# A change to a kernel

A Trainium2 kernel in raw Bass. Each change is traced through the code before it is run; then its result is given, and at the end why.

## The inputs

From the reference program:

~~~python
kernel_name = 'mk_gnn_resnorm_d4_gnn_r32_61b624'
~~~

The reference program's inputs, by name, type and shape:

~~~text
x: float32 [3125, 64]
src: int32 [100000]
dst: int32 [100000]
edge_attr_64: float32 [100000, 64]
edge_type_8: int32 [100000]
L0_gnn_W_self: float32 [64, 64]
L0_gnn_b_self: float32 [64]
L0_gnn_W: float32 [8, 64, 64]
L0_gnn_att_src: float32 [8, 64]
L0_gnn_att_dst: float32 [8, 64]
L0_gnn_bias: float32 [8, 64]
L1_gnn_weight1: float32 [64, 64]
L1_gnn_weight2: float32 [64, 64]
L2_gnn_W_msg: float32 [3, 64, 64]
L2_gnn_W_self: float32 [3, 64, 64]
L2_gnn_b: float32 [3, 64]
L3_gnn_u: float32 [16, 32]
L3_gnn_W1: float32 [128, 128]
L3_gnn_b1: float32 [128]
L3_gnn_W2: float32 [128, 128]
L3_gnn_b2: float32 [128]
L3_gnn_Wa: float32 [128, 224]
L3_gnn_ba: float32 [128]
L3_gnn_Wb: float32 [64, 128]
L3_gnn_bb: float32 [64]
~~~

## The kernel

This version passes the check below. Parts that the changes do not touch are left out, as marked.

~~~python
from contextlib import ExitStack
import concourse.bass as bass
from concourse import mybir
from concourse.alu_op_type import AluOpType as ALU
ACT = mybir.ActivationFunctionType
AX = mybir.AxisListType.X
F32 = mybir.dt.float32
BF16 = mybir.dt.bfloat16
F16 = mybir.dt.float16
I32 = mybir.dt.int32
U32 = mybir.dt.uint32
P = 128
N = 3125
E = 100000
D = 64
R = 8
H = 128
DU = 32
NT = -(-N // P)
NP = NT * P
PAD_NODE = -(-N // 16) * 16
EC = -(-E // P)
EP = EC * P
GN = P // R
NG = PAD_NODE // GN + 1
GW = 208
B = 8
NB0 = -(-((E + (NG - 1) * (P - 1)) // P + -(-(EP - E) // P)) // (2 * B)) * 2
NB3 = -(-(EC + NT + 1) // (2 * B)) * 2
NV = P * B
CR = (EP + P) // (20 * P) * P
MW = 7
RW = MW + D
TW = D + 2
UNIT = 4 * P
Q2 = (EP + NT * (UNIT - 1)) // UNIT
HR = 144
# ... lines 38 to 45 stand in the diff
CW = 512
DC = -(-NP // CW)
RING = 6
LONG = 4 * RING
AW = NT * GN
SW = AW + NT
SLOTS = NB0 * B + 1
PG = NP // GN
CG = CW // GN
HELD = 4
WHOLE = (NB0 - RING) // LONG
AHEAD = 1
# ... lines 58 to 64 stand in the diff
    def __init__(self, eng, sem):
        self.eng, self.sem, self.n = eng, sem, 0
    def __call__(self, ins):
        self.n += 1
        ins.then_inc(self.sem, 1)
        self.eng.wait_ge(self.sem, self.n)
        return self.n
# ... lines 72 to 82 left out
def edge_keys(nc, k):
    with Stage(nc) as c:
        def sb(name, shape, dt=F32):
            return c.enter_context(nc.sbuf_tensor(name, shape, dt))
        def sem(name):
            return c.semaphore(name)
# ... lines 89 to 101 left out
        rec = sb("rec", [P, EC, MW])
        pair = sb("pair", [P, P])
        fold = sb("fold", [P, 16])
        count = sb("count", [16, 16])
# ... lines 106 to 108 left out
        folded = c.enter_context(nc.psum_tensor("folded", [P, 512], F32))
        loaded, key_step, hot_ready, hist_ready = sem("loaded"), sem("key_step"), sem("hot_ready"), sem("hist_ready")
# ... lines 111 to 123 left out
        ones = sb("ones", [P, GW])
        scrap = sb("scrap", [P, GW])
# ... lines 126 to 394 left out
        def sb(name, shape, dt=F32):
            return c.enter_context(nc.sbuf_tensor(name, shape, dt))
        def sem(name):
            return c.semaphore(name)
# ... lines 399 to 405 left out
        none = sb("none", [P, SW], F16)
# ... lines 407 to 476 left out
        def sb(name, shape, dt=F32):
            return c.enter_context(nc.sbuf_tensor(f"gr_{name}", shape, dt))
        def sem(name):
            return c.semaphore(f"gr_{name}")
        iota_group = sb("iota_group", [P, GW])
        below = sb("below", [P, P], BF16)
        ones = sb("ones", [P, P], BF16)
# ... lines 484 to 486 left out
        scrap = sb("scrap", [P, GW])
        place = sb("place", [P, 1])
        place_i = sb("place_i", [P, 1], U32)
        rec = sb("rec", [P, RW])
        before = c.enter_context(nc.psum_tensor("gr_before", [P, CW], F32))
        column = c.enter_context(nc.psum_tensor("gr_column", [P, CW], F32))
        copied, masks_ready, step_sem, hot_ready = sem("copied"), sem("masks_ready"), sem("step"), sem("hot_ready")
        counted, place_ready, loaded, placed = sem("counted"), sem("place_ready"), sem("loaded"), sem("placed")
        passed, skipped, tail_copied = sem("passed"), sem("skipped"), sem("tail_copied")
# ... lines 496 to 550 left out
            def body(j, first):
                ch.wait()
                v.tensor_tensor(hot[:], k.group_f[:, bass.ds(j, 1)].to_broadcast([P, GW]), iota_group[:],
                                ALU.is_equal).then_inc(hot_ready, 1)
                dve.wait_ge(counted, j + 1)
                ch.step(v.tensor_tensor(places[:], before[:, 0:GW], next_place[:], ALU.add))
                ch(v.scalar_tensor_tensor(scrap[:], places[:], 1.0, hot[:], ALU.mult, ALU.mult, accum_out=place[:]))
                ch.step(v.tensor_tensor(next_place[:], column[:, 0:GW], next_place[:], ALU.add))
                if not first:
                    dve.wait_ge(placed, j * 32)
                v.tensor_copy(place_i[:], place[:]).then_inc(place_ready, 1)
# ... lines 562 to 573 left out
        self.eng, self.sem, self.base, self.n = eng, sem, 0, 0
# ... lines 575 to 581 left out
    def step(self, ins):
        self(ins)
        self.wait()
class Turn:
    def __init__(self, o, it=None):
        self.o, self.it = o, it
    def __call__(self, per, more=0):
# ... lines 589 to 607 left out
def attention(nc, k):
    with Stage(nc) as c:
        def sb(name, shape, dt=F32):
            return c.enter_context(nc.sbuf_tensor(f"at_{name}", shape, dt))
        def ps(name, shape, dt=F32):
            return c.enter_context(nc.psum_tensor(name, shape, dt))
        def sem(name):
            return c.semaphore(f"at_{name}")
        rec = sb("rec_s", [P, RING, B, MW])
# ... lines 617 to 622 left out
        count = sb("count_s", [P, 2, B + 1, SW], F16)
        hit = sb("hit", [P, 2, B, P])
        hit_t = sb("hit_t", [P, 2, B, P], BF16)
        run = sb("run", [P, 2, B, 2])
# ... lines 627 to 638 left out
        sums = ps("sums_ps", [P, 2, CW])
# ... lines 640 to 644 left out
        hot_ready, far_ready, masked_ready, top_ready = (sem("hot_ready"), sem("far_ready"), sem("masked_ready"),
                                                            sem("top_ready"))
# ... lines 647 to 655 left out
        iota_ready, run_start, passed = sem("iota_ready"), sem("run_start"), sem("passed")
# ... lines 657 to 681 left out
            def step(n):
                if n.has(4):
                    load(n, 4)
                if n.it is not None and n.o % RING == 0:
                    records(n.it * A_LOOP + (n.o // RING - 1), CR)
# ... lines 687 to 696 left out
            def step(n):
                if not n.has(0):
                    return
                s = n.o % RING
                pool.wait_ge(rec_loaded[s], (n.round(0) + 1) * (16 * B))
                if n.after(RING):
                    pool.wait_ge(hw_ready, n(1, 1 - RING))
                pool.sem_inc(passed, 1)
                for u in range(B):
                    if n.after(LEAD):
                        pool.wait_ge(near_ready, n(B, u + 1 - LEAD * B))
                        pool.sem_inc(passed, 1)
                    pool.indirect_dma_start(hs[:, s, u, :], None, k.table,
                                            bass.IndirectOffsetOnAxis(rec[:, s, u, 0:1].bitcast(U32), 0)
                                            ).then_inc(gathered[s], 16)
# ... lines 712 to 826 left out
            def step(n):
                if n.has(1):
                    carries(n, 1)
                    pe.wait_ge(hot_ready, n(1, 2))
                    counts(n, 1, 0)
                if n.has(-2):
                    gather_sums(n, -2, 0)
                if n.has(1):
                    counts(n, 1, 1)
                if n.has(-2):
                    gather_sums(n, -2, 1)
                if n.has(1):
                    counts(n, 1, 2)
                    scores(n, 1, 0)
                    counts(n, 1, 3)
                    scores(n, 1, 1)
                    counts(n, 1, 4)
                if n.has(0):
                    picks(n, 0)
                if n.has(1):
                    counts(n, 1, 5)
                if n.has(0):
                    picks(n, 1)
                if n.has(1):
                    counts(n, 1, 6)
                    counts(n, 1, 7)
            turns(pe, -1, step)
        @block.vector
        def _(dve):
# ... lines 856 to 866 left out
            def step(n):
# ... lines 868 to 944 left out
                if past:
                    groups = nc.values_load_multi_w_load_instructions(
                        k.att_row[0:1, 1, bass.ds(n(B, -2 * B), B)], engines=[mybir.EngineType.DVE],
                        min_val=0, max_val=NG, skip_runtime_bounds_check_because="clamped to the spare group")[1]
# ... lines 949 to 964 left out
            v.memset(count[:, :, 0:B, AW:SW], 0.0).then_inc(run_start, 1)
# ... lines 966 to 972 left out
def finish_attention(nc, k):
    with Stage(nc) as c:
        def sb(name, shape, dt=F32):
            return c.enter_context(nc.sbuf_tensor(name, shape, dt))
        def sem(name):
            return c.semaphore(name)
        inv = sb("inv", [P, NG - 1])
        by_group = sb("by_group", [GN, NT, 8, D])
        summed = sb("att_summed", [P, NT, D])
# ... lines 982 to 992 stand in the diff
# ... lines 993 to 995 left out
        per = 8
        halves = ((0, 13), (13, NT))
        @block.sync
        def _(sp):
            sp.wait_ge(cleared, 1)
            for i, (a, b) in enumerate(halves):
                sp.wait_ge(group_copied, b)
                for j in range(8 if i == 0 else 4):
                    sp.dma_start(summed[j * GN:(j + 1) * GN, a:b, :], by_group[:, a:b, j, :]).then_inc(moved[i], 16)
        @block.vector
        def _(dve):
            v = nc.vector
            step = Steps(dve, fin_step)
            v.memset(by_group[:, NT - 1], 0.0).then_inc(cleared, 1)
            step(v.reciprocal(inv[:], k.acc[:, 0:groups, D]))
            for t in range(NT):
                a, b = t * per, min(t * per + per, groups)
                v.tensor_tensor(k.acc[:, a:b, 0:D], k.acc[:, a:b, 0:D],
# ... lines 1014 to 1036 stand in the diff
        @block.tensor
# ... lines 1038 to 1047 left out
        def _(act):
            act.wait_ge(cleared, 1)
# ... lines 1050 to 1058 left out
def layernorm(nc, k, name, x_t=None, ahead=()):
    with Stage(nc) as c:
        def sb(n, shape, dt=F32):
            return c.enter_context(nc.sbuf_tensor(f"{name}_{n}", shape, dt))
        def sem(n):
            return c.semaphore(f"{name}_{n}")
# ... lines 1065 to 1068 left out
        turned = c.enter_context(nc.psum_tensor(f"{name}_turned", [P, 7, CW], F32))
        ln_step, var_ready, std_ready, normed, turned_ready = (sem("step"), sem("var_ready"), sem("std_ready"),
                                                               sem("normed"), sem("turned_ready"))
# ... lines 1072 to 1122 left out
def load_chunk(nc, k, eng, kind, q, odd):
    for g in range(8 * odd, groups_of_chunk(q), 16):
        a = q * CG + g + 8
        _, at = nc.values_load_multi_w_load_instructions(
# ... lines 1127 to 1131 left out
def neighbour_sum(nc, k, layer, order):
# ... lines 1133 to 1135 left out
    fresh, taken = (AHEAD, 0) if degree else (HELD, HELD)
    with Stage(nc) as c:
        def sb(n, shape, dt=F32):
            return c.enter_context(nc.sbuf_tensor(f"{name}_{n}", shape, dt))
        def sem(n):
            return c.semaphore(f"{name}_{n}")
        S = 5
        M = D + 1 if degree else D
# ... lines 1144 to 1146 left out
        total = c.enter_context(nc.psum_tensor(f"{name}_total", [P, 6, CW], F32))
# ... lines 1148 to 1153 left out
        used, v_ready, summed, copied, folded = sem("used"), sem("v_ready"), sem("summed"), sem("copied"), sem("folded")
        upper_ready, lower_ready, fold_ready = sem("upper_ready"), sem("lower_ready"), sem("fold_ready")
        step_sem, deg_asked, root_ready = sem("step"), sem("deg_asked"), sem("root_ready")
# ... lines 1157 to 1163 left out
        due = {}
# ... lines 1165 to 1369 left out
def degree_layer(nc, k):
    with Stage(nc) as c:
        def sb(n, shape, dt=F32):
            return c.enter_context(nc.sbuf_tensor(f"deg_{n}", shape, dt))
        def sem(n):
            return c.semaphore(f"deg_{n}")
        M = D + 1
# ... lines 1377 to 1381 left out
        turned = c.enter_context(nc.psum_tensor("deg_turned", [P, 7, CW], F32))
        zeroed, loaded, turned_ready, inner_ready = sem("zeroed"), sem("loaded"), sem("turned"), sem("inner_ready")
# ... lines 1384 to 1441 left out
def message_layers(nc, k, orders):
    with Stage(nc) as c:
        def sb(n, shape, dt=F32):
            return c.enter_context(nc.sbuf_tensor(f"msg_{n}", shape, dt))
        def sem(n):
            return c.semaphore(f"msg_{n}")
        L, S = 3, 5
# ... lines 1449 to 1457 left out
        total = c.enter_context(nc.psum_tensor("msg_total", [P, 3, CW], F32))
        prod = c.enter_context(nc.psum_tensor("msg_prod", [P, 2, CW], F32))
        turned = c.enter_context(nc.psum_tensor("msg_turned", [P, 2, CW], F32))
# ... lines 1461 to 1463 left out
        w_loaded, step_sem, first_ready, summed = sem("w_loaded"), sem("step"), sem("first_ready"), sem("summed")
# ... lines 1465 to 1469 left out
        due = {}
# ... lines 1471 to 1731 left out
        def sb(n, shape, dt=F32):
            return c.enter_context(nc.sbuf_tensor(f"et_{n}", shape, dt))
        def sem(n):
            return c.semaphore(f"et_{n}")
# ... lines 1736 to 1746 left out
        ps = c.enter_context(nc.psum_tensor("et_ps", [P, 7, CW], F32))
        row_loaded, w1a_loaded, loaded, step_sem = sem("row_loaded"), sem("w1a_loaded"), sem("loaded"), sem("step")
# ... lines 1749 to 1862 left out
def load_records(nc, k, sp, first, s):
    _, offs = nc.values_load_multi_w_load_instructions(
        k.visit_row[0:1, 0, bass.ds(first, B)], engines=[mybir.EngineType.SP],
        min_val=0, max_val=EP, skip_runtime_bounds_check_because="clamped to the table's end")
# ... lines 1867 to 1869 left out
def edge_loop(nc, k):
    with Stage(nc) as c:
        def sb(n, shape, dt=F32):
            return c.enter_context(nc.sbuf_tensor(f"el_{n}", shape, dt))
        def ps(n, shape, dt=F32):
            return c.enter_context(nc.psum_tensor(f"el_{n}", shape, dt))
        def sem(n):
            return c.semaphore(f"el_{n}")
        rec, pair, rec_loaded = k.el_rec, k.el_pair, k.el_loaded
# ... lines 1879 to 1891 left out
        run = sb("run", [P, NT])
# ... lines 1893 to 1896 left out
        ea_t = sb("ea_t", [D, 2, CW])
        h1 = sb("h1", [P, 2, CW])
        rows = sb("rows", [P, 4, 4, HR])
        miss_t = ps("miss_t", [P, B, P], BF16)
        ea_ps = ps("ea_ps", [P, 2, CW])
# ... lines 1902 to 1907 stand in the diff
        own_ready, rank_ready, first_ready, idx_ready, low_ready = (sem("own_ready"), sem("rank_ready"), sem("first_ready"),
                                                                    sem("idx_ready"), sem("low_ready"))
        ea_ready, ea_copied, constants, rows_clear = sem("ea_ready"), sem("ea_copied"), sem("constants"), sem("rows_clear")
        h1_ready, h1_done, h2_ready, rows_ready, passed = (sem("h1_ready"), sem("h1_done"), sem("h2_ready"),
# ... lines 1912 to 1922 stand in the diff
            j, r = (2 * o + h) % 4, (2 * o + h) // 4
# ... lines 1924 to 1930 stand in the diff
                    sp.wait_ge(ends_ready, it * EB + (o + 1 - RECS))
                    sp.sem_inc(passed, 1)
# ... lines 1933 to 1942 stand in the diff
                    for h in range(2):
                        j = (2 * o + h) % 4
                        pool.wait_ge(rows_ready, it * (4 * EB) + (4 * o + 2 * h + 2))
                        pool.sem_inc(passed, 1)
                        for u in range(4):
                            pool.indirect_dma_start(k.edge_rows,
                                                    bass.IndirectOffsetOnAxis(idx[:, o % RECS, 4 * h + u:4 * h + u + 1], 0),
                                                    rows[:, j, u, :], None).then_inc(scattered[j], 16)
# ... lines 1951 to 1956 stand in the diff
        @block.tensor
        def _(pe):
            def turn_ends(it, o, start):
                m, s = it * EB + o, o % 2
# ... lines 1961 to 1975 left out
            def turn_features(it, o, h, start):
                q, r = quads(it, o, h), o % RECS
                if h == 0:
                    pe.wait_ge(rec_loaded[r], it * (32 * B * EB // RECS) + (32 * B * (o // RECS) + 32 * B))
                if not start:
                    pe.wait_ge(ea_copied, q - 1)
                pe.sem_inc(passed, 1)
                for u in range(4):
                    t = pe.transpose(ea_ps[0:D, h, u * P:(u + 1) * P], rec[:, r, 4 * h + u, :], k.ident[:])
                t.then_inc(ea_ready, 1)
            def tiles_of(it, o):
                return nc.values_load_multi_w_load_instructions(
                    k.visit_row[0:1, 1, bass.ds(it * (EB * B) + o * B, B)], engines=[mybir.EngineType.PE],
                    min_val=0, max_val=NT, skip_runtime_bounds_check_because="clamped to the spare tile")[1]
            def product1(it, o, h, tiles, start):
                q, s = quads(it, o, h), o % 2
                pe.wait_ge(ea_copied, q + 1)
                pe.wait_ge(hit_t_ready, it * EB + (o + 1))
# ... lines 1994 to 2002 left out
            def product2(it, o, h, start):
# ... lines 2004 to 2008 left out
                for u in range(4):
# ... lines 2010 to 2016 stand in the diff
                    ranks(0, 0, True)
                    turn_features(0, 0, 0, True)
                    turn_features(0, 0, 1, True)
                    product1(0, 0, 0, now, True)
                for o in range(EB):
                    more = not (last and o == EB - 1)
                    start = first and o == 0
                    if more:
                        turn_ends(it, o + 1, False)
# ... lines 2026 to 2036 stand in the diff
        def _(act):
            a = nc.scalar
            def masks(it, o, start):
                m = it * EB + o
# ... lines 2041 to 2044 left out
            def features(it, o, h, start):
                q = quads(it, o, h)
                act.wait_ge(ea_ready, q + 1)
                if not start:
                    act.wait_ge(h1_ready, q - 1)
                a.copy(ea_t[:, h, :], ea_ps[0:D, h, :]).then_inc(ea_copied, 1)
            def relu1(it, o, h, start):
                q = quads(it, o, h)
                act.wait_ge(h1_ready, q + 1)
                if not start:
                    act.wait_ge(h2_ready, q - 1)
                a.activation(h1[:, h, :], h1_ps[:], ACT.Relu, bias=k.b1[:, 0:1]).then_inc(h1_done, 1)
            def relu2(it, o, h, start):
                q, j = quads(it, o, h), (2 * o + h) % 4
                act.wait_ge(low_ready, it * EB + (o + 1))
                if not start:
                    act.wait_ge(*spent(it, o - 2, h))
                a.copy(rows[:, j, :, H:H + 1], src_low[:, o % RECS, 4 * h:4 * h + 4].unsqueeze(2)).then_inc(rows_ready, 1)
# ... lines 2063 to 2069 stand in the diff
                    features(0, 0, 1, True)
                    relu1(0, 0, 0, True)
                    act.wait_ge(rows_clear, 1)
                for o in range(EB):
                    more = not (last and o == EB - 1)
                    start = first and o == 0
                    if more:
                        masks(it, o + 1, start)
                        features(it, o + 1, 0, False)
                    relu1(it, o, 1, start)
                    relu2(it, o, 0, first and o < 2)
                    if more:
# ... lines 2082 to 2087 stand in the diff
            v = nc.vector
            ch = Chain(dve, step_sem)
            def ends_of(it, o, start):
                m, s, r = it * EB + o, o % 2, o % RECS
                dve.wait_ge(rec_loaded[r], it * (32 * B * EB // RECS) + (32 * B * (o // RECS) + 32 * B))
# ... lines 2093 to 2098 left out
                v.tensor_tensor(miss[:, s], near[:, s].unsqueeze(2).to_broadcast([P, B, P]),
                                k.iota_row[:].unsqueeze(1).to_broadcast([P, B, P]), ALU.not_equal).then_inc(miss_ready, 1)
# ... lines 2101 to 2115 left out
            def places_of(it, o, first):
                m, s, r = it * EB + o, o % 2, o % RECS
                dve.wait_ge(rank_ready, m + 1)
                v.tensor_tensor(first_place[:, s], rank_ps[:, 0, :], run[:], ALU.add).then_inc(first_ready, 1)
                dve.wait_ge(first_ready, m * 2 + 1)
                v.tensor_tensor(run[:], run[:], rank_ps[:, 1, :], ALU.add).then_inc(first_ready, 1)
# ... lines 2122 to 2124 left out
                ch.step(v.scalar_tensor_tensor(aside[:, s], valid[:, s], 0.0, k.junk[:, s * B:s * B + B], ALU.is_equal,
                                               ALU.mult))
                if not (first and o < RECS):
                    for h in range(2):
# ... lines 2129 to 2140 stand in the diff
            ch.wait()
# ... lines 2142 to 2156 stand in the diff
            return c.enter_context(nc.sbuf_tensor(f"ts_{n}", shape, dt))
        def sem(n):
            return c.semaphore(f"ts_{n}")
        rows = sb("rows", [P, LOADS, 4, HR])
# ... lines 2161 to 2177 stand in the diff
            body(0, True)
            with eng.Fori(1, LAPS) as it:
                body(it, False)
# ... lines 2181 to 2184 left out
        def _(act):
            loads(act, mybir.EngineType.Activation, 1)
        @block.tensor
        def _(pe):
            def body(it, first):
# ... lines 2190 to 2196 stand in the diff
                    m.then_inc(summed, 1)
            body(0, True)
            with pe.Fori(1, LAPS) as it:
                body(it, False)
        @block.vector
# ... lines 2202 to 2210 stand in the diff
                dve.wait_ge(summed, it * LAP + (o + 1))
                if not first:
                    dve.wait_ge(added, it * LAP + o)
                at = k.sums[:, bass.ds(tile, 1), :].rearrange("p t h -> p (t h)")
# ... lines 2215 to 2235 stand in the diff
            return c.enter_context(nc.sbuf_tensor(f"nu_{n}", shape, dt))
        def sem(n):
            return c.semaphore(f"nu_{n}")
# ... lines 2239 to 2250 left out
        ps = c.enter_context(nc.psum_tensor("nu_ps", [P, 7, CW], F32))
# ... lines 2252 to 2262 left out
        def _(sp):
            for dst, src in ((wa_u, k.wa_u), (u0, k.u0), (ba, k.ba), (wa_x, k.wa_x)):
                sp.dma_start(dst[:], src).then_inc(w_loaded, 16)
            for g, (t0, t1) in enumerate(T):
                sp.wait_ge(normed, g + 1)
                full = min(t1, N // P)
# ... lines 2269 to 2391 left out
def gnn_stack_kernel(nc, x_rows, x_cols, src, dst, edge_type, edge_attr, w_cat, w_t, att_src, att_dst,
# ... lines 2393 to 2399 left out
    k.w1a, k.w1b_in, k.w2_in, k.b1_in, k.b2_rows = w1a, w1b, w2, b1, b2_rows
# ... lines 2401 to 2406 stand in the diff
    k.meta_copy = dram("meta_copy", [EP, MW])
    k.attr = dram("attr", [2 * (EP + P), D])
    k.count_row = dram("count_row", [GW])
    k.visit_i = dram("visit_i", [4, NV], I32)
    k.start_i = dram("start_i", [P, 4], I32)
    k.visit_f = dram("visit_f", [2, NV + 1])
    k.table = dram("table", [NP * R, TW])
    k.score_row = dram("score_row", [2, NP * R])
    with ExitStack() as c:
        def sb(name, shape, dt=F32):
            return c.enter_context(nc.sbuf_tensor(name, shape, dt))
        c.enter_context(nc.allow_non_contiguous_dma(reason="tables of a few thousand words, laid out once"))
        k.iota_row = sb("iota_row", [P, P])
        k.iota_p = sb("iota_p", [P, 1])
        k.visit_col = sb("visit_col", [P, B])
        k.iota_low = sb("iota_low", [P, P], F16)
        k.iota_wide = sb("iota_wide", [P, AW], F16)
        k.carry_by = sb("carry_by", [P, 2, P], F16)
        k.junk = sb("junk", [P, 2 * B])
# ... lines 2426 to 2433 stand in the diff
        k.ident_b = sb("ident_b", [P, P], BF16)
# ... lines 2435 to 2475 left out
        with ExitStack() as c2:
# ... lines 2477 to 2487 left out
            degree_layer(nc, k)
# ... lines 2489 to 2494 stand in the diff
            k.y = sb3("y", [P, NT + 1, 3, H], BF16)
            k.w1b = sb3("w1b", [D, H])
            k.w2 = sb3("w2", [H, H])
            k.b1 = sb3("b1", [H, 1])
# ... lines 2499 to 2504 left out
# ... lines 2505 to 2511 stand in the diff
    import numpy as np
    def pad(a, rows, value):
        return np.concatenate([a, np.full((rows - a.shape[0],) + a.shape[1:], value, a.dtype)])
# ... lines 2515 to 2543 left out
~~~

## The check

Each version is built for the chip and then run in the instruction-level simulator with its race detector on. The run must end, and the outputs must be finite and agree with the reference within bounds. A version can fail by a data race, a semaphore race, a deadlock, NaN or inf, wrong values, a read of memory that it has not written, or a refusal by the build. The simulator fills memory that was never written with NaN and refuses most reads of bytes that still belong to an earlier tile. The race detector takes semaphore waits and drains, with what follows from them, as order. Queue order serves between TensorE's matmuls and transposes, except in the row-tile case below; on another engine it does not order a compute instruction's write after an earlier compute instruction's read, whatever the distance. It also counts as data races, when nothing orders them, two engines on one PSUM bank and 32-partition quadrant, reads included; two matmuls from different row tiles of one tiling mode into one bank and quadrant; and two Pool instructions in which different Q7 cores both read or both write the same 16 partitions, the cores being counted from each operand's start partition. A wait on an engine's compute instruction covers its earlier compute instructions. Most reads of SBUF or PSUM bytes last written under another tensor's name are refused, padding included.

## Change 1, to the kernel above

~~~diff
--- before.py
+++ after.py
@@ -38,8 +38,11 @@
 JUNK = Q2 * UNIT
 RECS = 3
 EB = 6
-LAP = 20
-LOADS = 5
+TABLE_LAP = 9
+EARLY = (NB3 // EB - TABLE_LAP - 2) * 2 * EB
+LAP = 15
+LATE = -(-(Q2 - EARLY) // LAP) * LAP
+LOADS = 6
 BIG = float(2.0 ** 100)
 SLOPE = 0.2
 EPS = 1e-5
@@ -58,7 +61,8 @@
 FIRST_TILES = 12
 LEAD = 3
 assert NB3 % EB == 0 and EB % RECS == 0
-assert Q2 % LAP == 0 and LAP % LOADS == 0 and LAP % 4 == 0 and Q2 <= AW
+assert (2 * EB) % LOADS == 0 and (2 * EB) % 4 == 0 and EARLY <= P and LATE <= 2 * P
+assert EARLY * UNIT <= (TABLE_LAP * EB + 1) * B * P - NT * (P - 1) - NT * (UNIT - 1)
 assert NB0 * B <= NV and NB3 * B <= NV and NG < GW
 assert RING + LONG * WHOLE + 4 <= NB0 and 2 * P * B <= 2048 and NB0 <= P
 class Steps:
@@ -982,11 +986,9 @@
         group_ps = c.enter_context(nc.psum_tensor("group_ps", [P, 3, CW], F32))
         total_ps = c.enter_context(nc.psum_tensor("total_ps", [P, CW], F32))
         total = sb("src_total", [P, NT])
-        units = sb("src_units", [P, NT])
         units_i = sb("src_units_i", [P, NT], I32)
         unit_end = sb("src_unit_end", [P, NT])
         none = sb("src_none", [P, NT])
-        tile_of = sb("src_tile_of", [P, Q2])
         total_ready = sem("src_total_ready")
         fin_step, scaled = sem("fin_step"), sem("fin_scaled")
         group_ready, group_copied, cleared = sem("group_ready"), sem("group_copied"), sem("by_group_cleared")
@@ -1014,23 +1016,19 @@
                                 inv[:, a:b].unsqueeze(2).to_broadcast([P, b - a, D]), ALU.mult).then_inc(scaled, 1)
             dve.wait_ge(total_ready, 1)
             step(v.memset(none[:], 0.0))
-            step(v.memset(tile_of[:], 0.0))
             step(v.tensor_scalar(total[:], total_ps[:, 0:NT], float(UNIT - 1), None, ALU.add))
             step(v.tensor_copy(units_i[:], total[:]))
             step(v.tensor_single_scalar(units_i[:], units_i[:], 9, ALU.arith_shift_right))
-            step(v.tensor_copy(units[:], units_i[:]))
-            step(v.tensor_tensor_scan(unit_end[:], units[:], none[:], 0.0, ALU.add, ALU.add))
-            step(v.tensor_tensor(k.row_base[:], unit_end[:], units[:], ALU.subtract))
+            step(v.tensor_copy(k.units[:], units_i[:]))
+            step(v.tensor_tensor_scan(unit_end[:], k.units[:], none[:], 0.0, ALU.add, ALU.add))
+            step(v.tensor_tensor(k.row_base[:], unit_end[:], k.units[:], ALU.subtract))
             step(v.tensor_scalar(k.row_base[:], k.row_base[:], float(UNIT), -1.0, ALU.mult, ALU.add))
             step(v.tensor_scalar(total[:], unit_end[:], -1.0, 0.0, ALU.add, ALU.max))
             step(v.tensor_scalar(total[:], total[:], float(UNIT), None, ALU.mult))
             step(v.tensor_copy(k.last_row[:], total[0:1, :]))
-            for t in range(NT):
-                step(v.scalar_tensor_tensor(tile_of[:], k.iota_wide[:, 0:Q2], unit_end[:, t:t + 1], tile_of[:], ALU.is_ge,
-                                            ALU.add))
-            step(v.tensor_copy(k.quad_tile[:], tile_of[0:1, :]))
-            step(v.tensor_scalar(tile_of[:], k.iota_wide[:, 0:Q2], float(UNIT), total[:, NT - 1:NT], ALU.mult, ALU.min))
-            step(v.tensor_copy(k.quad_row[:], tile_of[0:1, :]))
+            step(v.tensor_scalar(k.last_unit[:], unit_end[:, NT - 1:NT], -1.0, None, ALU.add))
+            for i in range(2):
+                step(v.tensor_scalar(k.iota_p2[:, i:i + 1], k.iota_p[:], float(P * i), None, ALU.add))
             for i, (a, b) in enumerate(halves):
                 dve.wait_ge(moved[i], 16 * 8)
                 step(v.tensor_tensor(k.pre[:, a:b], k.pre[:, a:b], summed[:, a:b], ALU.add))
@@ -1902,6 +1900,23 @@
         h1_ps = ps("h1_ps", [P, CW])
         h2_ps = ps("h2_ps", [P, 2, CW])
         rank_ps = ps("rank_ps", [P, 2, NT])
+        quad_rows = sb("quad_rows", [P, LOADS, 4, HR])
+        quad_hot = sb("quad_hot", [P, 4, 4, P])
+        sum_ps = ps("sum_ps", [P, 4, H])
+        count = sb("src_count", [P, NT])
+        full_i = sb("src_full_i", [P, NT], I32)
+        full = sb("src_full", [P, NT])
+        taken = sb("src_taken", [P, NT + 1])
+        left = sb("src_left", [P, NT])
+        ends_at = sb("src_ends_at", [P, 2, NT])
+        ones = sb("src_ones", [P, NT])
+        scrap = sb("src_scrap", [P, NT])
+        found = sb("found", [P, 3, 2])
+        found_i = sb("found_i", [P, 6], I32)
+        quad_loaded = [sem(f"quad_loaded{i}") for i in range(LOADS)]
+        table_step, table_ready, table_written, list_loaded = (sem("table_step"), sem("table_ready"), sem("table_written"),
+                                                               sem("list_loaded"))
+        quad_hot_ready, summed, added, sums_clear = sem("quad_hot_ready"), sem("summed"), sem("added"), sem("sums_clear")
         scattered = [sem(f"scattered{j}") for j in range(4)]
         step_sem, ends_ready, miss_ready, miss_t_ready, hit_t_ready = (sem("step"), sem("ends_ready"), sem("miss_ready"),
                                                                        sem("miss_t_ready"), sem("hit_t_ready"))
@@ -1912,11 +1927,24 @@
                                                            sem("rows_ready"), sem("passed"))
         block = c.enter_context(nc.Block())
         LAPS = NB3 // EB
-        def laps(eng, body):
-            body(0, True, False)
-            with eng.Fori(1, LAPS - 1) as it:
-                body(it, False, False)
-            body(LAPS - 1, False, True)
+        FIRST, RUN, DRAIN = "first", "run", "drain"
+        def laps(eng, body, table=None):
+            body(0, True, False, None)
+            with eng.Fori(1, TABLE_LAP) as it:
+                body(it, False, False, None)
+            if table is not None:
+                table()
+            body(TABLE_LAP, False, False, None)
+            body(TABLE_LAP + 1, False, False, FIRST)
+            with eng.Fori(TABLE_LAP + 2, LAPS - 1) as it:
+                body(it, False, False, RUN)
+            body(LAPS - 1, False, True, DRAIN)
+        def slots(sums, o, lag):
+            if sums is None or (sums == FIRST and o < lag) or (sums == DRAIN and o >= lag):
+                return []
+            return [2 * (o - lag), 2 * (o - lag) + 1]
+        def nth(it, i):
+            return it * (2 * EB) + (i - 2 * EB * (TABLE_LAP + 1))
         def quads(it, o, h):
             return it * (2 * EB) + (2 * o + h)
         def spent(it, o, h):
@@ -1924,7 +1952,7 @@
             return scattered[j], it * (64 * EB // 2) + 64 * (r + 1)
         @block.sync
         def _(sp):
-            def body(it, first, last):
+            def body(it, first, last, sums):
                 for o in range(EB):
                     if first and o < RECS:
                         continue
@@ -1933,10 +1961,15 @@
                     sp.wait_ge(ea_ready, quads(it, o + 1 - RECS, 0))
                     sp.sem_inc(passed, 1)
                     load_records(nc, k, sp, it * (EB * B) + o * B, o % RECS)
+                if not first and not last and sums is None and isinstance(it, int):
+                    sp.wait_ge(table_ready, 1)
+                    sp.dma_start(k.quad_dram.rearrange("i p -> p i"), found_i[:]).then_inc(table_written, 16)
+                    sp.wait_ge(table_written, 16)
+                    sp.dma_start(k.quad_list[:], k.quad_dram.rearrange("(a i) p -> a i p", a=1)).then_inc(list_loaded, 16)
             laps(sp, body)
         @block.gpsimd
         def _(pool):
-            def body(it, first, last):
+            def body(it, first, last, sums):
                 for o in range(EB):
                     pool.wait_ge(idx_ready, it * EB + (o + 1))
                     pool.sem_inc(passed, 1)
@@ -1951,6 +1984,7 @@
             nc.gpsimd.memset(rows[:], 0.0).then_inc(rows_clear, 1)
             nc.gpsimd.tensor_copy(before_by[:], k.below[:]).then_inc(constants, 1)
             nc.gpsimd.tensor_copy(all_by[:], k.ones_f[:]).then_inc(constants, 1)
+            nc.gpsimd.memset(k.sums[:], 0.0).then_inc(sums_clear, 1)
             laps(pool, body)
             for j in range(4):
                 pool.wait_ge(scattered[j], 32 * NB3)
@@ -2010,7 +2044,16 @@
                     m = pe.matmul(h2_ps[:, h, u * P:(u + 1) * P], h1[:, h, u * P:(u + 1) * P], k.w2[:], start=False,
                                   stop=(u == 3))
                 m.then_inc(h2_ready, 1)
-            def body(it, first, last):
+            def sum_quads(it, some):
+                for i in some:
+                    pe.wait_ge(quad_hot_ready, nth(it, i + 1))
+                    if not (isinstance(it, int) and nth(it, i) < 4):
+                        pe.wait_ge(added, nth(it, i - 3))
+                    for r in range(4):
+                        m = pe.matmul(sum_ps[:, i % 4, :], quad_hot[:, i % 4, r, :], quad_rows[:, i % LOADS, r, 0:H],
+                                      start=(r == 0), stop=(r == 3))
+                    m.then_inc(summed, 1)
+            def body(it, first, last, sums):
                 now = tiles_of(it, 0)
                 if first:
                     turn_ends(0, 0, True)
@@ -2026,11 +2069,14 @@
                         ranks(it, o + 1, False)
                         turn_features(it, o + 1, 0, False)
                     product1(it, o, 1, now, False)
+                    due = slots(sums, o, 2)
+                    sum_quads(it, due[0:1])
                     product2(it, o, 0, start)
                     if more:
                         turn_features(it, o + 1, 1, False)
                         now = tiles_of(it, o + 1)
                         product1(it, o + 1, 0, now, False)
+                    sum_quads(it, due[1:2])
                     product2(it, o, 1, start)
             laps(pe, body)
         @block.scalar
@@ -2063,7 +2109,22 @@
                 act.wait_ge(h2_ready, q + 1)
                 a.activation(rows[:, j, :, 0:H], h2_ps[:, h, :].rearrange("p (u h) -> p u h", h=H), ACT.Relu
                              ).then_inc(rows_ready, 1)
-            def body(it, first, last):
+            def load_quads(it, some, at):
+                for i in some:
+                    if not (isinstance(it, int) and nth(it, i) < LOADS):
+                        act.wait_ge(summed, nth(it, i + 1 - LOADS))
+                        act.sem_inc(passed, 1)
+                    act.dma_start(quad_rows[:, i % LOADS].rearrange("p r f -> p (r f)"),
+                                  k.edge_rows[bass.ds(at[i], UNIT), :].rearrange("(p r) f -> p (r f)", p=P)
+                                  ).then_inc(quad_loaded[i % LOADS], 16)
+            def body(it, first, last, sums):
+                if sums == FIRST:
+                    act.wait_ge(list_loaded, 16)
+                if sums in (FIRST, RUN):
+                    at = nc.values_load_multi_w_load_instructions(
+                        k.quad_list[0:1, 0, bass.ds(it * (2 * EB) - 2 * EB * (TABLE_LAP + 1), 2 * EB)],
+                        engines=[mybir.EngineType.Activation], min_val=0, max_val=JUNK - UNIT,
+                        skip_runtime_bounds_check_because="a row in front of the spare ones")[1]
                 if first:
                     masks(0, 0, True)
                     features(0, 0, 0, True)
@@ -2082,6 +2143,8 @@
                         features(it, o + 1, 1, False)
                         relu1(it, o + 1, 0, False)
                     relu2(it, o, 1, first and o < 2)
+                    if sums in (FIRST, RUN):
+                        load_quads(it, slots(sums, o, 0), at)
             laps(act, body)
         @block.vector
         def _(dve):
@@ -2129,12 +2192,69 @@
                         dve.wait_ge(*spent(it, o - RECS, h))
                 v.tensor_tensor(idx[:, r], place[:, s], aside[:, s], ALU.add).then_inc(idx_ready, 1)
                 dve.wait_ge(first_ready, m * 2 + 2)
-            def body(it, first, last):
+            def table():
+                step = Steps(dve, table_step)
+                step(v.memset(ones[:], 1.0))
+                step(v.memset(taken[:], 0.0))
+                step(v.tensor_tensor(count[:], run[:], k.row_base[:], ALU.subtract))
+                step(v.tensor_copy(full_i[:], count[:]))
+                step(v.tensor_single_scalar(full_i[:], full_i[:], 9, ALU.arith_shift_right))
+                step(v.tensor_copy(full[:], full_i[:]))
+                step(v.tensor_tensor_scan(ends_at[:, 0], ones[:], full[:], 0.0, ALU.mult, ALU.add))
+                step(v.tensor_tensor(count[:], ends_at[:, 0], full[:], ALU.subtract))
+                step(v.tensor_scalar(count[:], count[:], -1.0, float(EARLY), ALU.mult, ALU.add))
+                step(v.tensor_scalar(count[:], count[:], 0.0, None, ALU.max))
+                step(v.tensor_tensor(taken[:, 0:NT], count[:], full[:], ALU.min))
+                step(v.tensor_tensor(left[:], k.units[:], taken[:, 0:NT], ALU.subtract))
+                step(v.tensor_tensor_scan(ends_at[:, 0], ones[:], taken[:, 0:NT], 0.0, ALU.mult, ALU.add))
+                step(v.tensor_tensor_scan(ends_at[:, 1], ones[:], left[:], 0.0, ALU.mult, ALU.add))
+                for i, (w, c, more) in enumerate(((0, 0, left[:]), (1, 0, taken[:, 1:NT + 1]), (1, 1, taken[:, 1:NT + 1]))):
+                    at = k.iota_p2[:, c:c + 1]
+                    step(v.scalar_tensor_tensor(scrap[:], ends_at[:, w], at, ones[:], ALU.is_le, ALU.mult,
+                                                accum_out=found[:, i, 0:1]))
+                    step(v.scalar_tensor_tensor(scrap[:], ends_at[:, w], at, more, ALU.is_le, ALU.mult,
+                                                accum_out=found[:, i, 1:2]))
+                    step(v.tensor_tensor(found[:, i, 1:2], found[:, i, 1:2], at, ALU.add))
+                    if w:
+                        step(v.tensor_tensor(found[:, i, 1:2], found[:, i, 1:2], taken[:, 0:1], ALU.add))
+                step(v.tensor_tensor(found[:, :, 1], found[:, :, 1], k.last_unit[:].to_broadcast([P, 3]), ALU.min))
+                step(v.tensor_scalar(found[:, :, 1], found[:, :, 1], float(UNIT), None, ALU.mult))
+                step(v.tensor_copy(found_i[:, 0:3], found[:, :, 1]))
+                v.tensor_copy(found_i[:, 3:6], found[:, :, 0]).then_inc(table_ready, 1)
+            def quad_hots(it, some):
+                for i in some:
+                    dve.wait_ge(quad_loaded[i % LOADS], nth_load(it, i))
+                    if not (isinstance(it, int) and nth(it, i) < 4):
+                        dve.wait_ge(summed, nth(it, i - 3))
+                    v.tensor_tensor(quad_hot[:, i % 4], quad_rows[:, i % LOADS, :, H:H + 1].to_broadcast([P, 4, P]),
+                                    k.iota_row[:].unsqueeze(1).to_broadcast([P, 4, P]), ALU.is_equal).then_inc(quad_hot_ready, 1)
+            def nth_load(it, i):
+                per = 16 * (2 * EB // LOADS)
+                return it * per + (16 * (i // LOADS) + 16 - per * (TABLE_LAP + 1))
+            def add_quads(it, some, tiles):
+                for i, tile in zip(some, tiles):
+                    dve.wait_ge(summed, nth(it, i + 1))
+                    if not (isinstance(it, int) and nth(it, i) < 1):
+                        dve.wait_ge(added, nth(it, i))
+                    at = k.sums[:, bass.ds(tile, 1), :].rearrange("p t h -> p (t h)")
+                    v.tensor_tensor(at, at, sum_ps[:, i % 4, :], ALU.add).then_inc(added, 1)
+            def body(it, first, last, sums):
+                if sums == FIRST:
+                    dve.wait_ge(list_loaded, 16)
+                    dve.wait_ge(sums_clear, 1)
                 for o in range(EB):
                     if not (last and o == EB - 1):
                         places_of(it, o + 1, first)
                     if not (last and o >= EB - 2):
                         ends_of(it, o + 2, False)
+                    due = slots(sums, o, 3)
+                    if due:
+                        tiles = nc.values_load_multi_w_load_instructions(
+                            k.quad_list[0:1, 3, bass.ds(it * (2 * EB) + (due[0] - 2 * EB * (TABLE_LAP + 1)), 2)],
+                            engines=[mybir.EngineType.DVE], min_val=0, max_val=NT,
+                            skip_runtime_bounds_check_because="a tile, or the spare one")[1]
+                        add_quads(it, due, tiles)
+                    quad_hots(it, slots(sums, o, 1))
             ch.begin(0)
             v.tensor_copy(run[:], k.row_base[:]).then_inc(step_sem, 1)
             ch.n = 1
@@ -2142,15 +2262,22 @@
             ends_of(0, 0, True)
             ends_of(0, 1, True)
             places_of(0, 0, True)
-            body(0, True, False)
+            body(0, True, False, None)
             start = ch.n
             steps = EB * (6 + 4)
-            with dve.Fori(1, LAPS - 1) as it:
+            def chained(it, sums):
                 ch.begin((it - 1) * steps + start)
-                body(it, False, False)
+                body(it, False, False, sums)
                 assert ch.n == steps, ch.n
+            with dve.Fori(1, TABLE_LAP) as it:
+                chained(it, None)
+            table()
+            chained(TABLE_LAP, None)
+            chained(TABLE_LAP + 1, FIRST)
+            with dve.Fori(TABLE_LAP + 2, LAPS - 1) as it:
+                chained(it, RUN)
             ch.begin((LAPS - 2) * steps + start)
-            body(LAPS - 1, False, True)
+            body(LAPS - 1, False, True, DRAIN)
 def tile_sums(nc, k):
     with Stage(nc) as c:
         def sb(n, shape, dt=F32):
@@ -2161,17 +2288,27 @@
         hot = sb("hot", [P, 4, 4, P])
         sum_ps = c.enter_context(nc.psum_tensor("ts_sum_ps", [P, 4, CW], F32))
         loaded = [sem(f"loaded{i}") for i in range(LOADS)]
-        hot_ready, summed, added, cleared = sem("hot_ready"), sem("summed"), sem("added"), sem("cleared")
+        hot_ready, summed, added = sem("hot_ready"), sem("summed"), sem("added")
         block = c.enter_context(nc.Block())
-        LAPS = Q2 // LAP
+        LAPS = LATE // LAP
+        def prior(o, ring):
+            return o - ring if o >= ring else max(range(o, LAP, ring)) - LAP
+        def nth_load(it, o):
+            r = o % LOADS
+            per = len(range(r, LAP, LOADS))
+            return it * (16 * per) + (16 * (o // LOADS) + 16)
+        def late_rows(it):
+            return k.quad_list[0:1, 1:3, :].rearrange("a i c -> a (i c)")[:, bass.ds(it * LAP, LAP)]
+        def late_tiles(it):
+            return k.quad_list[0:1, 4:6, :].rearrange("a i c -> a (i c)")[:, bass.ds(it * LAP, LAP)]
         def loads(eng, kind, odd):
             def body(it, first):
                 _, at = nc.values_load_multi_w_load_instructions(
-                    k.quad_row[0:1, bass.ds(it * LAP, LAP)], engines=[kind], min_val=0, max_val=JUNK - UNIT,
+                    late_rows(it), engines=[kind], min_val=0, max_val=JUNK - UNIT,
                     skip_runtime_bounds_check_because="a row in front of the spare ones")
                 for o in range(odd, LAP, 2):
                     if not first or o >= LOADS:
-                        eng.wait_ge(summed, it * LAP + (o - LOADS + 1))
+                        eng.wait_ge(summed, it * LAP + (prior(o, LOADS) + 1))
                     eng.dma_start(rows[:, o % LOADS].rearrange("p r f -> p (r f)"),
                                   k.edge_rows[bass.ds(at[o], UNIT), :].rearrange("(p r) f -> p (r f)", p=P)
                                   ).then_inc(loaded[o % LOADS], 16)
@@ -2190,7 +2327,7 @@
                 for o in range(LAP):
                     pe.wait_ge(hot_ready, it * LAP + (o + 1))
                     if not first or o >= 4:
-                        pe.wait_ge(added, it * LAP + (o - 3))
+                        pe.wait_ge(added, it * LAP + (prior(o, 4) + 1))
                     for r in range(4):
                         m = pe.matmul(sum_ps[:, o % 4, 0:H], hot[:, o % 4, r, :], rows[:, o % LOADS, r, 0:H],
                                       start=(r == 0), stop=(r == 3))
@@ -2202,9 +2339,9 @@
         def _(dve):
             v = nc.vector
             def hots(it, o, first):
-                dve.wait_ge(loaded[o % LOADS], it * (16 * LAP // LOADS) + (16 * (o // LOADS) + 16))
+                dve.wait_ge(loaded[o % LOADS], nth_load(it, o))
                 if not first:
-                    dve.wait_ge(summed, it * LAP + (o - 3))
+                    dve.wait_ge(summed, it * LAP + (prior(o, 4) + 1))
                 v.tensor_tensor(hot[:, o % 4], rows[:, o % LOADS, :, H:H + 1].to_broadcast([P, 4, P]),
                                 k.iota_row[:].unsqueeze(1).to_broadcast([P, 4, P]), ALU.is_equal).then_inc(hot_ready, 1)
             def add(it, o, tile, first):
@@ -2215,21 +2352,21 @@
                 v.tensor_tensor(at, at, sum_ps[:, o % 4, 0:H], ALU.add).then_inc(added, 1)
             def body(it, first, last):
                 tiles = nc.values_load_multi_w_load_instructions(
-                    k.quad_tile[0:1, bass.ds(it * LAP, LAP)], engines=[mybir.EngineType.DVE],
+                    late_tiles(it), engines=[mybir.EngineType.DVE],
                     min_val=0, max_val=NT, skip_runtime_bounds_check_because="a tile, or the spare one")[1]
                 for o in range(LAP):
-                    if not last or o + 3 < LAP:
+                    if o + 3 < LAP:
                         hots(it, o + 3, first and o == 0)
+                    elif not last:
+                        hots(it + 1, o + 3 - LAP, False)
                     add(it, o, tiles[o], first and o == 0)
-            v.memset(k.sums[:], 0.0).then_inc(cleared, 1)
-            dve.wait_ge(cleared, 1)
             for o in range(3):
                 hots(0, o, True)
             body(0, True, False)
             with dve.Fori(1, LAPS - 1) as it:
                 body(it, False, False)
             body(LAPS - 1, False, True)
-            dve.wait_ge(added, Q2)
+            dve.wait_ge(added, LATE)
 def node_update(nc, k, out):
     with Stage(nc) as c:
         def sb(n, shape, dt=F32):
@@ -2401,6 +2538,7 @@
     k.wa_x, k.wa_m, k.wa_u, k.u0, k.wb, k.ba, k.bb = wa_x, wa_m, wa_u, u0, wb, ba, bb
     def dram(name, shape, dt=F32):
         return nc.dram_tensor(name, shape, dt, kind="Internal").ap()
+    k.quad_dram = dram("quad_dram", [6, P], I32)
     k.edge_rows = dram("edge_rows", [JUNK + 2 * B * P, HR])
     k.slots = dram("slots", [P, SLOTS, SW], F16)
     k.meta = dram("meta", [EP + P, MW])
@@ -2426,8 +2564,9 @@
         k.iota_tile = sb("iota_tile", [P, NT])
         k.tile_new = sb("tile_new", [P, NT, B], BF16)
         k.row_base = sb("row_base", [P, NT])
-        k.quad_tile = sb("quad_tile", [1, Q2], I32)
-        k.quad_row = sb("quad_row", [1, Q2], I32)
+        k.units = sb("units", [P, NT])
+        k.last_unit = sb("last_unit", [P, 1])
+        k.iota_p2 = sb("iota_p2", [P, 2])
         k.last_row = sb("last_row", [1, NT], I32)
         k.ones_f = sb("ones_f", [P, P])
         k.ident = sb("ident", [P, P])
@@ -2489,6 +2628,8 @@
             layernorm(nc, k, "ln1", x_t=k.x_t)
             down, up = list(range(DC - 1, -1, -1)), list(range(DC))
             message_layers(nc, k, [down, up, down])
+        k.sums = sb("sums", [P, NT + 1, H])
+        k.quad_list = sb("quad_list", [1, 6, P], I32)
         with ExitStack() as c3:
             def sb3(name, shape, dt=F32):
                 return c3.enter_context(nc.sbuf_tensor(name, shape, dt))
@@ -2505,7 +2646,6 @@
             k.el_loaded = [c3.enter_context(nc.semaphore(f"el_rec_loaded{s}")) for s in range(RECS)]
             edge_tables(nc, k)
             edge_loop(nc, k)
-        k.sums = sb("sums", [P, NT + 1, H])
         tile_sums(nc, k)
         node_update(nc, k, out)
 def layout(i):
~~~

### Trace

1. Hunks in order.
 - Constants: `TABLE_LAP`, `EARLY`, `LATE`; `LAP` 20→15, `LOADS` 5→6; new asserts.
 - `finish_attention`: drops `units`, `tile_of`, `quad_tile` and `quad_row`; fills `k.units`, `k.last_unit`, `k.iota_p2`.
 - `edge_loop` tensors: `quad_rows` (6 slots), `quad_hot` (4), `sum_ps` [P, 4, H], table tensors, semaphores.
 - `laps` gains a table point and `sums` phases; adds `slots` and `nth`.
 - SP: `found_i` → `k.quad_dram` → `k.quad_list`. Pool: memset of `k.sums`.
 - PE: `sum_quads`. ACT: `load_quads`. DVE: `table`, `quad_hots`, `add_quads`, loop split.
 - `tile_sums`: list from `k.quad_list`, `prior`, `nth_load`, no memset.
 - `k.sums` is allocated earlier, beside the new `k.quad_list`.

2. Constants. NT = 25, EC = 782, EP = 100096, Q2 = 112871//512 = 220, NB3 = 51*2 = 102, LAPS = 17. EARLY = (17-9-2)*12 = 72; LATE = 10*15 = 150, so 72+150 ≥ 220. Asserts: 12%6 = 0, 12%4 = 0, 72 ≤ 128, 150 ≤ 256, and 36864 ≤ 55*1024-3175-12775 = 40370. All hold.

3. Slots. FIRST is lap 10, RUN is laps 11–15, DRAIN is lap 16. `load_quads` runs in laps 10–15, 72 quads. In RUN at o=0 with lag 2, the slots are -4 and -3, and `nth(11,-4)` = 132-4-120 = 8: the previous lap's quads 8 and 9. Python's modulo gives -4%6 = 2 = 8%6 and -4%4 = 0 = 8%4. DRAIN with lag 3 gives o = 0..2, the last six quads. The indices agree.

4. Can an early load read rows that no scatter has written? `table()` runs after lap 8, when `places_of` has covered batches 0..54, which is the assert's 55. The table takes only full 512-row units and at least 72 exist by the assert. The first load is issued in lap 10 after `relu2(10,0,1)`. Its `spent(10,-2,1)` is j=1, r=-1, so `scattered[1]` ≥ 1920; `relu2(10,0,0)` gives the same for j=0, and lap 9's `relu2(9,5,·)` waits `spent(9,3,·)`, j=2 and 3, through batch 57. Batches 0..57 have landed, 54 is enough. `rows` slots are reused only after full counts, so the counts are not met by later DMAs. This closes.

5. The table arithmetic. For early column c, the unit is c plus `left` of tiles whose end is ≤ c. For late column c it is c + `taken[0]` plus `taken[t+1]` for each finished tile; `taken[25]` is zeroed. Columns past the end clamp to `last_unit` (219*512 = 112128 = JUNK-UNIT at most) and name tile 25, the spare. Each DVE step waits on `table_step`; the last copy signals `table_ready`. SP waits it, writes DRAM, waits 16, then loads `quad_list`; ACT and DVE wait `list_loaded`. Only lap 9's SP body meets the condition, so it runs once. Rows and tiles agree.

6. Does `quad_rows` get overwritten early? Load n waits `summed` ≥ n-5, quad n-6 done, and that matmul followed the DVE hot that also read the slot. Closed. `quad_hot`: hot n waits `summed` ≥ n-3, quad n-4 done. Closed. `k.sums` is memset on Pool and DVE waits `sums_clear`. Closed.

7. PSUM space. `miss_t` is 8*128*2 = 2048 bytes, one bank; `ea_ps` two; `h1_ps` one; `h2_ps` two; `rank_ps` one; `sum_ps` 4*128*4 = 2048 bytes, one. That is eight of eight. It fits, but all four accumulators of `sum_ps` share one bank, whereas `tile_sums` uses `[P, 4, CW]`, one bank each.

8. Question: can PE write one slot of `sum_ps` while DVE reads another? The Trainium skill's PSUM page states that two engines on one bank and quadrant at once collide, even at disjoint columns, and that guarding must be by bank. PE: `pe.wait_ge(added, nth(it, i - 3))` before quad n waits only for adds through n-4, the same column slot. DVE: `dve.wait_ge(summed, nth(it, i + 1))` waits only for quad n itself.
 Lap 10, o=3: DVE adds quads 0 and 1 (lag 3), and PE sums quads 2 and 3 (lag 2). Quad 2's matmul writes columns 256–383; it needs `quad_hot_ready` ≥ 3. Hots 2 and 3 were issued at DVE o=2. At lap 10 `nth` < 4 skips the `added` wait altogether. The add of quad 0 needs `summed` ≥ 1, posted in PE's o=2. So the add of quad 0 and the matmul of quad 2 both proceed with no wait between them.

9. Could another chain order the pair? Matmul 2 sits in PE's o=3 body after `ranks(it,4)` and `product1(it,3,1)`. DVE's `places_of(4)` waits `rank_ready` from `ranks(4)`, issued before matmul 2, so it gives no order after matmul 2. In the other direction, PE's needs from DVE at o=3 are `ends_of(4)` and first places of batch 3, issued at DVE o=2 before the adds at o=3. `product1` waits `ea_copied` and `hit_t_ready` for batch 3, earlier still; ACT's `low_ready` for batch 3 comes from DVE o=1. No printed wait covers the add. The waits inside `turn_ends`, `ranks` and part of `product1` are left out, but the change does not touch them, and likely none of them covers the add.

10. A middle trip, lap 12, o=3: PE quad 26 (144+2-120) waits `added` ≥ 23, quads 0..22; DVE at that step adds 24 and 25, needing `summed` 25 and 26. Matmul 26 and the add of 24 again share the bank with no edge. Lap 16, o=2: DVE adds quads 70 and 71 while PE has nothing left, so the last trip alone closes.

11. `tile_sums`. `prior(0,6)` = 12-15 = -3, `prior(0,4)` = -3, `prior(3,4)` = 11-15 = -4: each names the last user of that slot in the lap before. `nth_load` for slot 0 counts three loads a lap, 48, and for slot 3 two, 32. `hots(it+1, ...)` at o=12 waits `summed` for 12, whose hot was issued at o=9. No cycle; each slot there has its own bank.

12. Weighing. SBUF growth is some 40 KiB in this stage and its total cannot be formed from the printed lines, a lesser risk. The indices, the table and the DRAM ordering hold. The one-bank `sum_ps`, with PE writing one slot while DVE reads another and only same-slot waits, is unordered from lap 10 on. The forecast is a reported PSUM bank conflict, a data race.

Verdict before the run: it fails with a data race (chance of passing: 9 in 100).

### Result

The version failed with a data race.

~~~text
PsumBankConflict: PSUM bank conflict (core 0): DVE READ(el_sum_ps) and the earlier PE WRITE(el_sum_ps) both use PSUM bank 7, partitions 0-31, and nothing orders them: the earlier instruction is PE instruction #9569 and engine DVE is only synchronized with PE instructions through #9522.
Prior Instruction I-40730 :  PE Matmult out=[dt.float32@el_sum_ps_set+384:[[512, 128], [1, 128]]] in=[dt.float32@el_quad_rows_set+2160:[[3456, 128], [1, 128]], dt.float32@el_quad_hot_set+1920:[[2048, 128], [1, 128]]] start_tensor_calc=False stop_tensor_calc=True tile_size=(128, 128) tile_position=(0, 0)  update:S[el_summed]++1
Current Instruction I-46675 : DVE TensorTensor out=[dt.float32@sums_set:R[DVE_tmp_46680][[3328, 128], [1, 128]]] in=[dt.float32@sums_set:R[DVE_tmp_46680][[3328, 128], [1, 128]], dt.float32@el_sum_ps_set:[[512, 128], [1, 128]]] op=AluOpType.add  update:S[el_added]++1
~~~

## Trying a fix

Step 8 found this: `el_sum_ps` lies wholly in bank 7. PE #9569 writes its slot 3 (+384) while DVE adds slot 0, synchronized only through #9522. All eight banks are used (step 7), so PE and DVE must take turns, a pair at a time to suit the lags.

~~~diff
--- before.py
+++ after.py
@@ -2048,6 +2048,6 @@
                 for i in some:
                     pe.wait_ge(quad_hot_ready, nth(it, i + 1))
-                    if not (isinstance(it, int) and nth(it, i) < 4):
-                        pe.wait_ge(added, nth(it, i - 3))
+                    if not (isinstance(it, int) and nth(it, some[0]) < 1):
+                        pe.wait_ge(added, nth(it, some[0]))
                     for r in range(4):
                         m = pe.matmul(sum_ps[:, i % 4, :], quad_hot[:, i % 4, r, :], quad_rows[:, i % LOADS, r, 0:H],
@@ -2071,5 +2071,4 @@
                     product1(it, o, 1, now, False)
                     due = slots(sums, o, 2)
-                    sum_quads(it, due[0:1])
                     product2(it, o, 0, start)
                     if more:
@@ -2077,5 +2076,5 @@
                         now = tiles_of(it, o + 1)
                         product1(it, o + 1, 0, now, False)
-                    sum_quads(it, due[1:2])
+                    sum_quads(it, due)
                     product2(it, o, 1, start)
             laps(pe, body)
@@ -2234,5 +2233,5 @@
             def add_quads(it, some, tiles):
                 for i, tile in zip(some, tiles):
-                    dve.wait_ge(summed, nth(it, i + 1))
+                    dve.wait_ge(summed, nth(it, some[-1] + 1))
                     if not (isinstance(it, int) and nth(it, i) < 1):
                         dve.wait_ge(added, nth(it, i))
~~~

A pair's matmuls now follow every earlier add, and its adds follow both matmuls, so bank 7 has one user at a time. The new risk is deadlock: PE at step o waits for DVE's adds of step o, which need PE's `ranks(it, o + 1)`, issued earlier, and sums of step o-1. Left-out waits in `ends_of` and a fault hidden in later laps or `tile_sums` remain the main doubts. Passing is likelier than not. Chance of passing: 73 in 100.

The patched version passed the check.

The run confirms that pairwise turns on bank 7 satisfy the check without deadlock, through `tile_sums`; the patched version was not run on a chip. The patch cures the fault but gives up overlap between `sum_quads` and `add_quads`, and the first sum's place before `product2(it, o, 0, start)`. The turns are needed while all the slots of `sum_ps` lie in one bank; spreading them over a second bank would first need one freed, for instance one of the two of `ea_ps`. No run tested a hunk alone.

## Why change 1 failed

The rule that decides the case is the one of the PSUM page of the Trainium skill: one bank and quadrant, whatever the columns. Before the change these sums ran only in `tile_sums`, whose `[P, 4, CW]` gives each slot its own bank, so waits by slot were enough. By that page a chip would be harmed when the accesses overlap in time: it raises `PSUM_COLLISION` and the colliding reader mostly gets wrong data.

The trace in hindsight. Steps 7 and 8 decided it: the count of eight banks and the waits by slot only both hold, and the message's bank fits the count. The pair traced in step 8 was quads 0 and 2; the message shows slots 0 and 3, likely the same fault one quad later. Step 10 is false where it says that the last trip closes: that holds only for o=2 of lap 16. At o=0 and o=1 of that lap PE sums quads 68 to 71 while DVE adds quads 66 to 69, with the same waits by slot. Step 9 relied partly on left-out waits in `turn_ends`, `ranks` and `product1`; the message settles that none ordered the pair it reports. The result also settles the SBUF doubt in step 12: the build accepted the kernel. The patched version's pass bears out the indices, the table and `tile_sums` as steps 3, 5 and 11 traced them.

To carry over. When a change packs several rotating PSUM accumulators into one bank, check that each engine's waits order it against the other engines' accesses to every slot of that bank in the same quadrants, not just to its own slot.
